# A change to a kernel

A Trainium2 kernel in Tile for eight cores. Each change is traced through the code before it is run; then its result is given, and at the end why.

## The reference

~~~python
import numpy as np
import jax
import jax.numpy as jnp
def _softmax(x, axis=-1):
    return jax.nn.softmax(x, axis=axis)
def _gelu(x):
    return jax.nn.gelu(x, approximate=True)
def _silu(x):
    return jax.nn.silu(x)
def _sigmoid(x):
    return jax.nn.sigmoid(x)
def _layernorm(x, axis=-1, eps=1e-05):
    m = jnp.mean(x, axis=axis, keepdims=True)
    v = jnp.var(x, axis=axis, keepdims=True)
    return (x - m) / jnp.sqrt(v + eps)
def _scatter_add(tgt, idx, src, axis=0):
    return tgt.at[idx].add(src)
def _segment_sum(src, seg, n):
    return jax.ops.segment_sum(src, seg, n)
kernel_name = 'mk_conv_preact_d2_conv_nhwc384_r4_81de7d'
def setup_float32(seed: int=0):
    np.random.seed(seed)
    _w = jnp.asarray
    def _rec_inputs():
        import jax
        import jax.numpy as jnp
        _gk = jax.random.key(0)
        x = -0.0001476 + 0.9999 * jax.random.normal(jax.random.fold_in(_gk, 1), (32, 56, 56, 96), jnp.float32)
        return x
    x = _rec_inputs()
    def _L0_conv_setup():
        import jax, jax.numpy as jnp
        import numpy as np
        B, H, W, C = (32, 56, 56, 96)
        HEADS, K, PAD, STRIDE = (12, 3, 1, 2)
        KK = K * K
        key = jax.random.key(0)
        ks = jax.random.split(key, 5)
        x = jax.random.normal(ks[0], (B, H, W, C), jnp.float32)
        W_v = jax.random.normal(ks[1], (C, C), jnp.float32) / np.float32(np.sqrt(C))
        W_a = jax.random.normal(ks[2], (C, KK * KK * HEADS), jnp.float32) / np.float32(np.sqrt(C))
        b_a = jnp.zeros((KK * KK * HEADS,), jnp.float32)
        W_o = jax.random.normal(ks[3], (C, C), jnp.float32) / np.float32(np.sqrt(C))
        b_o = jnp.zeros((C,), jnp.float32)
        return {'x': x, 'W_v': W_v, 'W_a': W_a, 'b_a': b_a, 'W_o': W_o, 'b_o': b_o}
    _L0_conv_all = _L0_conv_setup()
    _L0_conv_in = {k: v for k, v in _L0_conv_all.items() if k in ('W_v', 'W_a', 'b_a', 'W_o', 'b_o')}
    del _L0_conv_all
    def _L1_conv_setup():
        import jax, jax.numpy as jnp
        import numpy as np
        from jax import lax
        key = jax.random.key(0)
        k1, k2 = jax.random.split(key)
        x = jax.random.normal(k1, (16, 28, 28, 96), dtype=jnp.float32)
        w = jax.random.normal(k2, (3, 3, 96, 1), dtype=jnp.float32)
        return {'x': x, 'w': w}
    _L1_conv_all = _L1_conv_setup()
    _L1_conv_in = {k: v for k, v in _L1_conv_all.items() if k in ('w',)}
    del _L1_conv_all
    return {'x': x, 'L0_conv_W_v': _L0_conv_in['W_v'], 'L0_conv_W_a': _L0_conv_in['W_a'], 'L0_conv_b_a': _L0_conv_in['b_a'], 'L0_conv_W_o': _L0_conv_in['W_o'], 'L0_conv_b_o': _L0_conv_in['b_o'], 'L1_conv_w': _L1_conv_in['w']}
def reference_float32(x, L0_conv_W_v, L0_conv_W_a, L0_conv_b_a, L0_conv_W_o, L0_conv_b_o, L1_conv_w):
    import jax
    import jax.numpy as jnp
    def _L0_conv_ref(x, W_v, W_a, b_a, W_o, b_o):
        import jax, jax.numpy as jnp
        import numpy as np
        B, H, W, C = (32, 56, 56, 96)
        HEADS, K, PAD, STRIDE = (12, 3, 1, 2)
        KK = K * K
        b, hh, ww, c = x.shape
        hd = c // HEADS
        h, w = (-(-hh // STRIDE), -(-ww // STRIDE))
        scale = hd ** (-0.5)
        ii = (jnp.arange(h) * STRIDE)[:, None] + jnp.arange(K)
        jj = (jnp.arange(w) * STRIDE)[:, None] + jnp.arange(K)
        v = x @ W_v
        v_pad = jnp.pad(v, ((0, 0), (PAD, PAD), (PAD, PAD), (0, 0)))
        v_patch = v_pad[:, ii[:, :, None, None], jj[None, None, :, :], :]
        v_un = v_patch.transpose(0, 1, 3, 2, 4, 5).reshape(b, h * w, KK, HEADS, hd).transpose(0, 3, 1, 2, 4)
        x_pool = x.reshape(b, h, STRIDE, w, STRIDE, c).mean(axis=(2, 4))
        a = x_pool @ W_a + b_a
        a = a.reshape(b, h * w, HEADS, KK, KK).transpose(0, 2, 1, 3, 4)
        a = jax.nn.softmax(a * scale, axis=-1)
        out = jnp.einsum('bnpqk,bnpkd->bnpqd', a, v_un)
        out = out.transpose(0, 2, 3, 1, 4).reshape(b, h, w, K, K, c).transpose(0, 1, 3, 2, 4, 5)
        folded = jnp.zeros((b, hh + 2 * PAD, ww + 2 * PAD, c), x.dtype)
        folded = folded.at[:, ii[:, :, None, None], jj[None, None, :, :], :].add(out)
        y = folded[:, PAD:PAD + hh, PAD:PAD + ww, :]
        return y @ W_o + b_o
    def _L1_conv_ref(x, w):
        import jax, jax.numpy as jnp
        import numpy as np
        from jax import lax
        kh, kw, C, mult = w.shape
        w_clip = jnp.clip(w, -1.0, 1.0)
        binary_kernel = w_clip + lax.stop_gradient(jnp.sign(w_clip) - w_clip)
        k = binary_kernel.reshape(kh, kw, 1, C * mult)
        out = lax.conv_general_dilated(x, k, window_strides=(1, 1), padding='SAME', rhs_dilation=(1, 1), dimension_numbers=('NHWC', 'HWIO', 'NHWC'), feature_group_count=C)
        return out
    def _gn(v, G=32, eps=1e-05):
        B_, H_, W_, C_ = v.shape
        g = v.reshape(B_, H_, W_, G, C_ // G)
        m = jnp.mean(g, axis=(1, 2, 4), keepdims=True)
        s = jnp.var(g, axis=(1, 2, 4), keepdims=True)
        return ((g - m) / jnp.sqrt(s + eps)).reshape(v.shape)
    def _ln_c(v, eps=1e-06):
        m = jnp.mean(v, axis=-1, keepdims=True)
        s = jnp.var(v, axis=-1, keepdims=True)
        return (v - m) / jnp.sqrt(s + eps)
    def _ln_t(v, eps=1e-05):
        m = jnp.mean(v, axis=-1, keepdims=True)
        s = jnp.var(v, axis=-1, keepdims=True)
        return (v - m) / jnp.sqrt(s + eps)
    def _to_tokens(v):
        B_, H_, W_, C_ = v.shape
        return v.reshape(B_, H_ * W_, C_)
    def _from_tokens(t, like):
        return t.reshape(like.shape)
    x = x + _L0_conv_ref(_gn(x), L0_conv_W_v, L0_conv_W_a, L0_conv_b_a, L0_conv_W_o, L0_conv_b_o)
    x = x + _L1_conv_ref(_gn(x), L1_conv_w)
    return x
_drawn_inputs = setup_float32
def setup_float32(seed=0):
    import zlib
    import numpy as np
    out = dict(_drawn_inputs(seed))
    spreads = {'L0_conv_b_a': (0.0, 0.58), 'L0_conv_b_o': (0.0, 0.1)}
    factors = {}
    for name, (base, spread) in spreads.items():
        noise = np.random.default_rng([zlib.crc32(name.encode()), seed]).standard_normal(out[name].shape)
        drawn = base * np.exp(spread * noise) if base else spread * noise
        out[name] = jnp.asarray(drawn.astype(out[name].dtype))
    for name, factor in factors.items():
        out[name] = (out[name] * factor).astype(out[name].dtype)
    return out
def setup_inputs():
    return {k: jnp.asarray(v).astype(jnp.bfloat16) for k, v in setup_float32(0).items()}
def reference(**inputs):
    out = reference_float32(**{k: v.astype(jnp.float32) for k, v in inputs.items()})
    return jax.tree.map(lambda v: v.astype(jnp.bfloat16), out)
~~~

## The kernel

This version passes the check below.

~~~python
import numpy as np
from concourse import bass, mybir
from concourse.libnrt import (
    PhysicalAddress,
    get_dma_mask_from_physical,
    logical_to_physical_core_id,
)
BF = mybir.dt.bfloat16
F32 = mybir.dt.float32
AF = mybir.ActivationFunctionType
ALU = mybir.AluOpType
NIMG = 4
TLW = 9 * 512 + 16
NE = 492
def input_shard_spec():
    return {"x": (("core_a", "core_b", "hbm"), None, None, None)}
def V(ap, off, dims, p0=None, p1=None):
    a = ap[:] if p0 is None else ap[p0:p1]
    return bass.AP(a.tensor, a.offset + off, [a.ap[0]] + [list(d) for d in dims])
def _bf(a):
    import ml_dtypes
    return np.asarray(a, dtype=ml_dtypes.bfloat16)
GUARD = True
def kernel(tc, ins, outs):
    nc = tc.nc
    x, out = ins["x"], outs[0]
    w_v, w_a, b_a = ins["L0_conv_W_v"], ins["L0_conv_W_a"], ins["L0_conv_b_a"]
    w_o, b_o, w_c = ins["L0_conv_W_o"], ins["L0_conv_b_o"], ins["L1_conv_w"]
    rbuf = [
        nc.dram_tensor(f"rbuf{n}", [7, 56, 56, 96], BF) for n in range(NIMG)
    ]
    with (
        tc.sbuf_pool(name="const", bufs=1) as cp,
        tc.sbuf_pool(name="work", bufs=1) as wp,
        tc.psum_pool(name="ps", bufs=1) as pp,
        tc.collective(
            replica_groups=[list(range(8))],
            shared_outs=[rb[:] for rb in rbuf],
            sems=NIMG,
        ) as tcc,
    ):
        X = []
        for n in range(NIMG):
            t = cp.tile([128, 14 * 192], BF, name=f"X{n}")
            nc.gpsimd.memset(t[:], 0.0)
            X.append(t)
        for n in range(NIMG):
            for ib in range(4):
                nc.sync.dma_start(
                    out=V(X[n], 0, [[192, 14], [1, 192]], 32 * ib, 32 * ib + 28),
                    in_=x[n, 14 * ib : 14 * ib + 14, :, :].rearrange(
                        "r (j two) c -> j r (two c)", two=2
                    ),
                )
        def const(name, arr, dt):
            d = nc.inline_tensor(arr, name=name + "_d")
            t = cp.tile(list(arr.shape), dt, name=name)
            nc.scalar.dma_start(out=t[:], in_=d[:, :])
            return t
        eye = np.eye(128, dtype=np.float32)
        ident = const("ident", _bf(eye), BF)
        nident = const("nident", _bf(-eye), BF)
        identf = const("identf", eye[:96, :96].copy(), F32)
        i2 = const("i2", _bf(np.concatenate([eye[:64, :64]] * 2, 0)), BF)
        grp = np.kron(np.eye(32), np.ones((3, 3))).astype(np.float32) / (56 * 56 * 3.0)
        grpm = const("grpm", grp, F32)
        mj = (np.arange(128) % 32 < 27).astype(np.float32)
        mi = (np.arange(128) < 96).astype(np.float32)
        def mask(T, last):
            m = np.ones((128, T, 9, 12), np.float32)
            m1 = np.ones((128, 4 * T * 12))
            m3 = np.ones((128, T, 2, 12))
            m2 = np.ones((128, T, 2, 12)) * mj[:, None, None, None]
            m0 = np.ones((128, T, 12)) * mj[:, None, None]
            if last:
                m3[:, T - 1] *= mi[:, None, None]
                m0[:, T - 1] *= mi[:, None]
            return np.concatenate(
                [m1, m3.reshape(128, -1), m2.reshape(128, -1), m0.reshape(128, -1)], 1
            ).astype(np.float32)
        maskt = [const("mask0", mask(4, False), F32), const("mask1", mask(3, True), F32)]
        ones = cp.tile([128, 8], BF, name="ones")
        nc.gpsimd.memset(ones[:], 1.0)
        mhalf = cp.tile([96, 1], F32, name="mhalf")
        nc.gpsimd.memset(mhalf[:], -0.5)
        wa_st = cp.tile([97, 972], BF, name="wa_st")
        nc.scalar.dma_start(out=wa_st[0:96, :], in_=w_a[:, :])
        nc.scalar.dma_start(out=wa_st[96:97, :], in_=b_a[:].unsqueeze(0))
        wa = cp.tile([97, 2 * NE], BF, name="wa")
        def wcp(dst, cnt, src):
            dims = [c for c in cnt]
            so, ss = src
            sz = 1
            ds = []
            for c in reversed(dims):
                ds.insert(0, [sz, c])
                sz *= c
            nc.vector.tensor_copy(
                out=V(wa, dst, ds), in_=V(wa_st, so, [[s, c] for s, c in zip(ss, dims)])
            )
        for qi, q in enumerate((4, 5, 7, 8)):
            wcp(qi * 108, (3, 3, 12), (q * 9, (1, 3, 81)))
        wcp(432, (2, 2, 12), (4, (1, 3, 81)))
        wcp(480, (12,), (8, (81,)))
        B0 = NE
        for qi, q in enumerate((3, 6)):
            wcp(B0 + qi * 72, (2, 3, 12), (q * 9 + 1, (1, 3, 81)))
        wcp(B0 + 144, (2, 3, 12), (27, (27, 3, 81)))
        wcp(B0 + 216, (2, 3, 12), (9, (9, 1, 81)))
        for qi, q in enumerate((1, 2)):
            wcp(B0 + 288 + qi * 72, (3, 2, 12), (q * 9 + 3, (1, 3, 81)))
        wcp(B0 + 432, (3, 12), (0, (1, 81)))
        wcp(B0 + 468, (2, 12), (3, (3, 81)))
        wv_st = cp.tile([96, 96], BF, name="wv_st")
        nc.scalar.dma_start(out=wv_st[:], in_=w_v[:, :])
        wv = cp.tile([96, 96], BF, name="wv")
        nc.vector.tensor_copy(
            out=V(wv, 0, [[12, 8], [1, 12]]), in_=V(wv_st, 0, [[1, 8], [8, 12]])
        )
        wo = cp.tile([96, 96], BF, name="wo")
        for d in range(8):
            nc.scalar.dma_start(
                out=wo[12 * d : 12 * d + 12, :],
                in_=w_o.rearrange("(h d) n -> d h n", d=8)[d],
            )
        bo_st = cp.tile([96, 1], BF, name="bo_st")
        nc.scalar.dma_start(out=bo_st[:], in_=b_o[:].unsqueeze(1))
        bo = cp.tile([96, 1], F32, name="bo")
        nc.vector.tensor_copy(out=bo[:], in_=bo_st[:])
        wc_st = cp.tile([96, 9], BF, name="wc_st")
        nc.scalar.dma_start(
            out=wc_st[:], in_=w_c.rearrange("kh kw c o -> c (kh kw o)")
        )
        wcs = cp.tile([96, 9], F32, name="wcs")
        wcn = cp.tile([96, 9], F32, name="wcn")
        nc.vector.tensor_scalar(wcs[:], wc_st[:], 0.0, None, op0=ALU.is_gt)
        nc.vector.tensor_scalar(wcn[:], wc_st[:], 0.0, None, op0=ALU.is_lt)
        nc.vector.tensor_tensor(wcs[:], wcs[:], wcn[:], op=ALU.subtract)
        diag = cp.tile([96, 10, 96], BF, name="diag")
        for t in range(9):
            nc.vector.tensor_scalar(
                diag[:, t, :], ident[0:96, 0:96], wcs[:, t : t + 1], None, op0=ALU.mult
            )
        nc.vector.tensor_copy(out=diag[:, 9, :], in_=ident[0:96, 0:96])
        def pair(name, shape, dt=BF, n=2, p=96):
            r = []
            for k in range(n):
                t = cp.tile([p] + shape, dt, name=f"{name}{k}")
                nc.gpsimd.memset(t[:], 0.0)
                r.append(t)
            return r
        xT = pair("xT", [TLW])
        xn = pair("xn", [TLW])
        x1 = pair("x1", [TLW])
        xn2 = pair("xn2", [TLW], n=1) * 2
        xp = pair("xp", [8 * 128 + 16], p=97)
        for t in xp:
            nc.gpsimd.memset(t[96:97, :], 4.0)
        VT = pair("VT", [5 * 17 * 96], p=128)
        NB = 9
        def groupstats(st, tag):
            ps = pp.tile([96, 2], F32, name="gs_ps", tag="misc", bufs=2)
            nc.tensor.matmul(ps[:], grpm[:], st[:], start=True, stop=True)
            m = wp.tile([96, 2], F32, name="gs_m", tag="gs_m", bufs=2)
            nc.vector.tensor_copy(out=m[:], in_=ps[:])
            v = wp.tile([96, 1], F32, name="gs_v", tag="gs_v", bufs=2)
            nc.vector.scalar_tensor_tensor(
                out=v[:], in0=m[:, 0:1], scalar=m[:, 0:1], in1=m[:, 1:2],
                op0=ALU.mult, op1=ALU.subtract,
            )
            nc.vector.tensor_scalar(v[:], v[:], -1.0, 1e-5, op0=ALU.mult, op1=ALU.add)
            s = wp.tile([96, 1], F32, name="gs_s", tag="gs_s", bufs=2)
            nc.gpsimd.tensor_tensor(s[:], v[:], mhalf[:], op=ALU.pow)
            t = wp.tile([96, 1], F32, name="gs_t", tag="gs_t", bufs=2)
            nc.vector.scalar_tensor_tensor(
                out=t[:], in0=m[:, 0:1], scalar=-1.0, in1=s[:],
                op0=ALU.mult, op1=ALU.mult,
            )
            return s, t
        def interior(t, i0=0, ni=7):
            return V(t, (i0 + 1) * 512 + 2, [[32, 16 * ni], [1, 28]])
        def halos(t):
            nc.vector.tensor_copy(
                out=V(t, 8 * 512, [[128, 4], [1, 96]]),
                in_=V(t, 512 + 32, [[128, 4], [1, 96]]),
            )
            nc.vector.tensor_copy(
                out=V(t, 256 + 32, [[128, 2], [1, 96]]),
                in_=V(t, 7 * 512 + 256, [[128, 2], [1, 96]]),
            )
        def stageA(n):
            b = n % 2
            Xn = X[n]
            gr = pp.tile([96, 98], F32, name="gram", tag="misc", bufs=2)
            for k in range(28):
                blk = Xn[:, k * 96 : k * 96 + 96]
                nc.tensor.matmul(gr[:, 0:96], blk, blk, start=(k == 0), stop=(k == 27))
            for k in range(28):
                blk = Xn[:, k * 96 : k * 96 + 96]
                nc.tensor.matmul(
                    gr[:, 96:98], blk, ones[:, 0:2], start=(k == 0), stop=(k == 27)
                )
            st = wp.tile([96, 2], F32, name="st", tag="st", bufs=2)
            junk = wp.tile([96, 96], F32, name="junk", tag="junkg", bufs=2)
            nc.vector.tensor_copy(out=st[:, 0:1], in_=gr[:, 96:97])
            nc.vector.scalar_tensor_tensor(
                out=junk[:], in0=gr[:, 0:96], scalar=1.0, in1=identf[:],
                op0=ALU.mult, op1=ALU.mult, accum_out=st[:, 1:2],
            )
            s, t = groupstats(st, "a")
            for h in range(4):
                ni = 2 if h < 3 else 1
                ps = pp.tile([96, 1024], BF, name="xT_ps", tag="misc", bufs=2)
                for u in range(4 * ni):
                    k = 8 * h + u
                    nc.tensor.transpose(
                        ps[:, u * 128 : u * 128 + 128],
                        Xn[:, k * 96 : k * 96 + 96],
                        ident[:],
                    )
                nc.scalar.activation(
                    interior(xT[b], 2 * h, ni),
                    V(ps, 0, [[32, 16 * ni], [1, 28]]),
                    AF.Identity,
                )
            nc.vector.tensor_scalar(
                interior(xn[b]), interior(xT[b]), s[:], t[:], op0=ALU.mult, op1=ALU.add
            )
            halos(xn[b])
            tmp = wp.tile([96, 8, 256], BF, name="ptmp", tag="ptmp", bufs=1)
            nc.vector.tensor_tensor(
                tmp[:],
                V(xn[b], 512, [[512, 8], [1, 256]]),
                V(xn[b], 512 + 256, [[512, 8], [1, 256]]),
                op=ALU.add,
            )
            nc.vector.tensor_tensor(
                V(xp[b], 0, [[128, 8], [1, 128]], 0, 96),
                tmp[:, :, 0:128],
                tmp[:, :, 128:256],
                op=ALU.add,
            )
            for R0 in range(0, 17, 5):
                nr = min(5, 17 - R0)
                ps = pp.tile([128, 2, 512], F32, name="v_ps", tag="w2", bufs=3)
                for co in range(2):
                    for r in range(nr):
                        rr = R0 + r - 1
                        ro, i2_ = rr % 2, rr // 2
                        off = (i2_ + 1) * 512 + (2 * ro + co) * 128 + 2
                        nc.tensor.matmul(
                            ps[:, co, r * 96 : r * 96 + 96],
                            xn[b][:, off : off + 128],
                            wv[:],
                            start=True, stop=True,
                        )
                nc.scalar.activation(
                    V(VT[b], 17 * 96 + R0 * 96, [[17 * 96, 2], [1, nr * 96]]),
                    ps[:, :, 0 : nr * 96],
                    AF.Identity,
                )
            S = 17 * 96
            nc.scalar.dma_start(
                out=V(VT[b], 3 * S, [[1, 2 * S]], 0, 127),
                in_=V(VT[b], S, [[1, 2 * S]], 1, 128),
            )
            nc.scalar.dma_start(
                out=V(VT[b], 0, [[1, S]], 1, 128),
                in_=V(VT[b], 2 * S, [[1, S]], 0, 127),
            )
            E = []
            for bt, (i0, T) in enumerate(((0, 4), (4, 3))):
                e = wp.tile([128, T, 2 * NE], BF, name=f"E{bt}", tag=f"E{bt}", bufs=2)
                for ti in range(T):
                    ii = i0 + ti
                    ps = pp.tile([128, 2, 512], F32, name="l_ps", tag="w2", bufs=3)
                    def S_(di, dj):
                        o = (ii + di) * 128 + 2 + dj
                        return xp[b][:, o : o + 128]
                    segs = (
                        (0, 0, 432, S_(0, 0), 0),
                        (0, 432, 60, S_(1, 1), 432),
                        (1, 0, 216, S_(0, 1), NE),
                        (1, 216, 216, S_(1, 0), NE + 216),
                        (1, 432, 60, S_(1, 1), NE + 432),
                    )
                    for k, (bk, o, w, lhs, wo_) in enumerate(segs):
                        nc.tensor.matmul(
                            ps[:, bk, o : o + w], lhs, wa[:, wo_ : wo_ + w],
                            start=(o == 0), stop=not GUARD, skip_group_check=True,
                        )
                    if GUARD:
                        M = wp.tile([128, 9 * 12], F32, name="M", tag="M", bufs=2)
                        M2 = wp.tile([128, 5 * 12], F32, name="M2", tag="M2", bufs=2)
                        Mb = wp.tile([128, 9 * 12], BF, name="Mb", tag="Mb", bufs=2)
                        def red(dst, bk, o, nq, nk):
                            nc.vector.tensor_reduce(
                                out=dst.rearrange("p (q h) -> p q h", h=12),
                                in_=V(ps, bk * 512 + o, [[nk * 12, nq], [1, 12], [12, nk]]),
                                axis=mybir.AxisListType.X,
                                op=ALU.max,
                            )
                        red(M[:, 0:48], 0, 0, 4, 9)
                        red(M[:, 48:72], 1, 0, 2, 6)
                        red(M2[:, 0:24], 1, 144, 2, 3)
                        red(M2[:, 24:48], 1, 216, 2, 3)
                        red(M[:, 72:96], 1, 288, 2, 6)
                        red(M[:, 96:108], 1, 432, 1, 5)
                        red(M2[:, 48:60], 0, 432, 1, 4)
                        nc.vector.tensor_copy(out=Mb[:, 0:48], in_=M[:, 0:48])
                        nc.vector.tensor_tensor(
                            Mb[:, 48:108], M[:, 48:108], M2[:], op=ALU.max
                        )
                        subs = (
                            (0, 0, 4, 9, 0), (0, 432, 1, 5, 96),
                            (1, 0, 2, 6, 48), (1, 144, 2, 3, 48),
                            (1, 216, 2, 3, 72), (1, 288, 2, 6, 72),
                            (1, 432, 1, 5, 96),
                        )
                        for bk, o, nq, nk, mo in subs:
                            nc.tensor.matmul(
                                V(ps, bk * 512 + o, [[nk * 12, nq], [12, nk], [1, 12]]),
                                nident[:],
                                V(Mb, mo, [[12, nq], [0, nk], [1, 12]]),
                                start=False, stop=True, skip_group_check=True,
                            )
                    nc.scalar.activation(
                        e[:, ti, :].rearrange("p (b f) -> p b f", b=2),
                        ps[:, :, 0:NE],
                        AF.Exp,
                        scale=float(0.25 * 8.0 ** -0.5),
                    )
                dn = pp.tile([128, 512], F32, name="den", tag="misc", bufs=2)
                TS = 2 * NE
                o1, o3, o2, o0 = 0, 48 * T, 72 * T, 96 * T
                regs = (
                    (o1, 4, 108, [(k * 12) for k in range(9)], None),
                    (o3, 2, 72, [NE + 288 + k * 12 for k in range(6)],
                     (36, [NE + 216 + k * 12 for k in range(3)])),
                    (o2, 2, 72, [NE + k * 12 for k in range(6)],
                     (36, [NE + 144 + k * 12 for k in range(3)])),
                    (o0, 1, 0, [432 + k * 12 for k in range(4)]
                     + [NE + 432 + k * 12 for k in range(5)], None),
                )
                for ro_, nq, qs, offs, extra in regs:
                    lst = [(o, qs) for o in offs]
                    if extra:
                        lst += [(o, extra[0]) for o in extra[1]]
                    for k, (o, q_) in enumerate(lst):
                        nc.tensor.matmul(
                            dn[:, ro_ : ro_ + T * nq * 12].rearrange(
                                "p (t q h) -> p t q h", t=T, q=nq
                            ),
                            ident[:],
                            V(e, o, [[TS, T], [q_, nq], [1, 12]]),
                            start=(k == 0), stop=(k == len(lst) - 1),
                            skip_group_check=True,
                        )
                rf = wp.tile([128, 432], F32, name="rf", tag="rf", bufs=1)
                r = wp.tile([128, 432], BF, name="r", tag="r", bufs=2)
                W = 108 * T
                nc.vector.reciprocal(out=rf[:, 0:W], in_=dn[:, 0:W])
                nc.vector.tensor_tensor(
                    r[:, 0:W], rf[:, 0:W], maskt[bt][:], op=ALU.mult
                )
                def norm(o, nq, nk, ro_):
                    if nq > 1:
                        for t_ in range(T):
                            ap = V(e, t_ * TS + o, [[nk * 12, nq], [12, nk], [1, 12]])
                            nc.vector.tensor_tensor(
                                ap, ap,
                                V(r, ro_ + t_ * nq * 12, [[12, nq], [0, nk], [1, 12]]),
                                op=ALU.mult,
                            )
                    else:
                        ap = V(e, o, [[TS, T], [12, nk], [1, 12]])
                        nc.vector.tensor_tensor(
                            ap, ap, V(r, ro_, [[12, T], [0, nk], [1, 12]]), op=ALU.mult
                        )
                norm(0, 4, 9, o1)
                norm(432, 1, 4, o0)
                norm(NE, 2, 6, o2)
                norm(NE + 144, 2, 3, o2)
                norm(NE + 216, 2, 3, o3)
                norm(NE + 288, 2, 6, o3)
                norm(NE + 432, 1, 5, o0)
                def addto(od, dd, os_, ds):
                    a = V(e, od, dd)
                    nc.vector.tensor_tensor(a, a, V(e, os_, ds), op=ALU.add)
                addto(108 + 72, [[TS, T], [216, 2], [1, 36]],
                      NE + 144, [[TS, T], [36, 2], [1, 36]])
                addto(216 + 24, [[TS, T], [36, 6], [1, 12]],
                      NE + 216, [[TS, T], [12, 6], [1, 12]])
                addto(324 + 96, [[TS, T], [1, 12]], NE + 432, [[TS, T], [1, 12]])
                addto(NE + 72 + 24, [[TS, T], [36, 2], [1, 12]],
                      NE + 444, [[TS, T], [12, 2], [1, 12]])
                addto(NE + 288 + 72 + 48, [[TS, T], [1, 24]],
                      NE + 468, [[TS, T], [1, 24]])
                E.append(e)
            return E
        def stageB(n, E):
            b = n % 2
            VTb = VT[b]
            S = 17 * 96
            sums = wp.tile([96, 7], F32, name="x1s", tag="x1s", bufs=2)
            for ii in range(7):
                e, ti = (E[0], ii) if ii < 4 else (E[1], ii - 4)
                eo = ti * 2 * NE
                PR = wp.tile([128, 64 * 96 + 32], BF, name="PR", tag="PR", bufs=2)
                nc.gpsimd.memset(PR[:, 64 * 96 :], 0.0)
                r0 = 2 * ii * 96
                def prod(po, nq, ncc, nr, cs0, rofs, eofs):
                    w = ncc * nr * 96
                    for q in range(nq):
                        nc.vector.tensor_tensor(
                            V(PR, po + q * w, [[nr * 96, ncc], [12, nr * 8], [1, 12]])
                            if False
                            else V(PR, po + q * w, [[96, ncc * nr], [12, 8], [1, 12]]),
                            V(VTb, cs0 * S + r0 + rofs * 96, [[S, ncc], [1, nr * 96]]),
                            V(e, eo + eofs + q * ncc * nr * 12,
                              [[12, ncc * nr], [0, 8], [1, 12]]),
                            op=ALU.mult,
                        )
                prod(0, 4, 3, 3, 0, 0, 0)
                prod(3456, 2, 2, 3, 3, 0, NE)
                prod(3456 + 1152, 2, 3, 2, 0, 3, NE + 288)
                prod(3456 + 2304, 1, 2, 2, 3, 3, 432)
                lists = (
                    [k for k in range(0, 9)],
                    [k for k in range(9, 18)] + [36 + k for k in range(6)],
                    [k for k in range(18, 27)] + [48 + k for k in range(6)],
                    [k for k in range(27, 36)] + [42 + k for k in range(6)]
                    + [54 + k for k in range(6)] + [60 + k for k in range(4)],
                )
                ps = pp.tile([128, 2, 512], F32, name="y_ps", tag="w2", bufs=3)
                for cls, lst in enumerate(lists):
                    for k, pk in enumerate(lst):
                        for r in range(2):
                            nc.tensor.matmul(
                                ps[:, r, cls * 64 : cls * 64 + 64],
                                PR[64 * r : 64 * r + 64, pk * 96 : pk * 96 + 128],
                                i2[64 * r : 64 * r + 64, :],
                                start=(k == 0), stop=(k == len(lst) - 1),
                                tile_position=(64 * r, 0),
                                skip_group_check=True,
                            )
                yT = wp.tile([96, 512], BF, name="yT", tag="yT", bufs=2)
                nc.scalar.activation(
                    V(yT, 0, [[64, 2], [128, 4], [1, 64]]),
                    V(ps, 0, [[512, 2], [64, 4], [1, 64]], 0, 96),
                    AF.Identity,
                )
                px = pp.tile([96, 512], F32, name="px", tag="misc", bufs=2)
                nc.tensor.matmul(px[:], wo[:], yT[:], start=True, stop=False)
                o = (ii + 1) * 512 + 2
                nc.tensor.matmul(
                    px[:], ident[0:96, 0:96], xT[b][:, o : o + 512],
                    start=False, stop=True,
                )
                nc.scalar.activation(
                    interior(x1[b], ii, 1),
                    V(px, 0, [[32, 16], [1, 28]]),
                    AF.Identity,
                    bias=bo[:],
                    accum_out=sums[:, ii : ii + 1],
                )
            return sums
        def stageC(n, sums):
            b = n % 2
            st = wp.tile([96, 2], F32, name="st2", tag="st", bufs=2)
            nc.vector.tensor_reduce(
                out=st[:, 0:1], in_=sums[:], axis=mybir.AxisListType.X, op=ALU.add
            )
            nc.scalar.activation(
                interior(xn2[b]), interior(x1[b]), AF.Square, accum_out=st[:, 1:2]
            )
            s, t = groupstats(st, "c")
            nc.vector.tensor_scalar(
                interior(xn2[b]), interior(x1[b]), s[:], t[:], op0=ALU.mult, op1=ALU.add
            )
            halos(xn2[b])
            ob = wp.tile([128, 7 * 384], BF, name="ob", tag="ob", bufs=2)
            for h in range(4):
                ni = 2 if h < 3 else 1
                ps = pp.tile([128, 2, 512], F32, name="c_ps", tag="w2", bufs=3)
                for u in range(ni):
                    ii = 2 * h + u
                    for ro in range(2):
                        for co in range(2):
                            dst = ps[:, u, (2 * ro + co) * 96 : (2 * ro + co) * 96 + 96]
                            for tap in range(10):
                                if tap < 9:
                                    dr, dc = tap // 3 - 1, tap % 3 - 1
                                    r_, c_ = ro + dr, co + dc
                                    o = (
                                        (ii + 1 + r_ // 2) * 512
                                        + (2 * (r_ % 2) + c_ % 2) * 128
                                        + 2 + c_ // 2
                                    )
                                    src = xn2[b]
                                else:
                                    o = (ii + 1) * 512 + (2 * ro + co) * 128 + 2
                                    src = x1[b]
                                nc.tensor.matmul(
                                    dst, src[:, o : o + 128], diag[:, tap, :],
                                    start=(tap == 0), stop=(tap == 9),
                                )
                nc.scalar.activation(
                    ob[:, 2 * h * 384 : (2 * h + ni) * 384].rearrange(
                        "p (u f) -> p u f", u=ni
                    ),
                    ps[:, 0:ni, 0:384],
                    AF.Identity,
                )
            return ob
        def obv(ob, ib):
            return V(ob, 0, [[192, 14], [1, 192]], 32 * ib, 32 * ib + 28)
        def send(n, ob):
            for ib in range(4):
                nc.sync.dma_start(
                    out=out[n, 14 * ib : 14 * ib + 14, :, :].rearrange(
                        "r (j two) c -> j r (two c)", two=2
                    ),
                    in_=obv(ob, ib),
                )
            for arm in tc.SwitchCoreId([mybir.EngineType.Pool], n=256):
                rank = arm.logical % 8
                dst = logical_to_physical_core_id(
                    arm.logical - rank, arm.node_id_4 & 1, trn_type="TRN2"
                )
                if rank == 0:
                    if n == 0:
                        tcc.wait_entry_barrier(synchronizes=[rbuf[0][:]])
                else:
                    pa = PhysicalAddress.from_phys(dst)
                    mask = get_dma_mask_from_physical(arm.pa.phys, dst)
                    for ib in range(4):
                        tcc.remote_dma(
                            rbuf[n][rank - 1, 14 * ib : 14 * ib + 14, :, :].rearrange(
                                "r (j two) c -> j r (two c)", two=2
                            ),
                            obv(ob, ib),
                            remote_sem=tcc.sems[n],
                            pid=pa.pnc,
                            routing_id=pa.rid,
                            dma_engine_mask=mask,
                        )
        def recv(n):
            for arm in tc.SwitchCoreId(
                [mybir.EngineType.Pool, mybir.EngineType.SP], n=256
            ):
                rank = arm.logical % 8
                me = arm.pa.phys
                if rank == 0:
                    total = 0
                    for r in range(1, 8):
                        src = logical_to_physical_core_id(
                            arm.logical + r, arm.node_id_4 & 1, trn_type="TRN2"
                        )
                        total += 4 * bin(get_dma_mask_from_physical(src, me)).count("1")
                    tcc.wait_inc(tcc.sems[n], total, acquire=[rbuf[n][:]])
                    for r in range(1, 8):
                        nc.sync.dma_start(
                            out=out[4 * r + n].rearrange("a b c -> a (b c)"),
                            in_=rbuf[n][r - 1].rearrange("a b c -> a (b c)"),
                        )
        Es, sm = {}, {}
        Es[0] = stageA(0)
        Es[1] = stageA(1)
        for n in range(NIMG):
            sm[n] = stageB(n, Es[n])
            ob = stageC(n, sm[n])
            send(n, ob)
            if n + 2 < NIMG:
                Es[n + 2] = stageA(n + 2)
            if n > 0:
                recv(n - 1)
        recv(NIMG - 1)
~~~

## The check

Each version is built for the chip and then run in the instruction-level simulator with its race detector on. The run must end, and the outputs must be finite and agree with the reference within bounds. A version can fail by a data race, a semaphore race, a deadlock, NaN or inf, wrong values, a read of memory that it has not written, or a refusal by the build. The simulator fills memory that was never written with NaN and refuses most reads of bytes that still belong to an earlier tile. Tile gives a tile its slot at its first write; tiles of one tag take their slots in the order in which the code first writes them, while other ready work may be reordered; a deadlock over slots is found when the kernel is built. The race detector takes semaphore waits and drains, with what follows from them, as order. Queue order serves between TensorE's matmuls and transposes, except in the row-tile case below; on another engine it does not order a compute instruction's write after an earlier compute instruction's read, whatever the distance. It also counts as data races, when nothing orders them, two engines on one PSUM bank and 32-partition quadrant, reads included; two matmuls from different row tiles of one tiling mode into one bank and quadrant; and two Pool instructions in which different Q7 cores both read or both write the same 16 partitions, the cores being counted from each operand's start partition. A wait on an engine's compute instruction covers its earlier compute instructions. Most reads of SBUF or PSUM bytes last written under another tensor's name are refused, padding included.

## Change 1, to the kernel above

~~~diff
--- before.py
+++ after.py
@@ -20,7 +20,7 @@
 def _bf(a):
     import ml_dtypes
     return np.asarray(a, dtype=ml_dtypes.bfloat16)
-GUARD = True
+GUARD = False
 def kernel(tc, ins, outs):
     nc = tc.nc
     x, out = ins["x"], outs[0]
@@ -42,11 +42,11 @@
         X = []
         for n in range(NIMG):
             t = cp.tile([128, 14 * 192], BF, name=f"X{n}")
-            nc.gpsimd.memset(t[:], 0.0)
+            nc.vector.memset(t[:], 0.0)
             X.append(t)
         for n in range(NIMG):
             for ib in range(4):
-                nc.sync.dma_start(
+                (nc.sync if n or ib % 2 else nc.scalar).dma_start(
                     out=V(X[n], 0, [[192, 14], [1, 192]], 32 * ib, 32 * ib + 28),
                     in_=x[n, 14 * ib : 14 * ib + 14, :, :].rearrange(
                         "r (j two) c -> j r (two c)", two=2
@@ -66,20 +66,10 @@
         grpm = const("grpm", grp, F32)
         mj = (np.arange(128) % 32 < 27).astype(np.float32)
         mi = (np.arange(128) < 96).astype(np.float32)
-        def mask(T, last):
-            m = np.ones((128, T, 9, 12), np.float32)
-            m1 = np.ones((128, 4 * T * 12))
-            m3 = np.ones((128, T, 2, 12))
-            m2 = np.ones((128, T, 2, 12)) * mj[:, None, None, None]
-            m0 = np.ones((128, T, 12)) * mj[:, None, None]
-            if last:
-                m3[:, T - 1] *= mi[:, None, None]
-                m0[:, T - 1] *= mi[:, None]
-            return np.concatenate(
-                [m1, m3.reshape(128, -1), m2.reshape(128, -1), m0.reshape(128, -1)], 1
-            ).astype(np.float32)
-        maskt = [const("mask0", mask(4, False), F32), const("mask1", mask(3, True), F32)]
-        ones = cp.tile([128, 8], BF, name="ones")
+        big = 1.0e18
+        bigj = const("bigj", _bf(np.diag(big * (1.0 - mj))), BF)
+        bigi = const("bigi", _bf(np.diag(big * (1.0 - mi))), BF)
+        ones = cp.tile([128, 192], BF, name="ones")
         nc.gpsimd.memset(ones[:], 1.0)
         mhalf = cp.tile([96, 1], F32, name="mhalf")
         nc.gpsimd.memset(mhalf[:], -0.5)
@@ -136,27 +126,38 @@
         nc.vector.tensor_scalar(wcs[:], wc_st[:], 0.0, None, op0=ALU.is_gt)
         nc.vector.tensor_scalar(wcn[:], wc_st[:], 0.0, None, op0=ALU.is_lt)
         nc.vector.tensor_tensor(wcs[:], wcs[:], wcn[:], op=ALU.subtract)
-        diag = cp.tile([96, 10, 96], BF, name="diag")
-        for t in range(9):
-            nc.vector.tensor_scalar(
-                diag[:, t, :], ident[0:96, 0:96], wcs[:, t : t + 1], None, op0=ALU.mult
-            )
-        nc.vector.tensor_copy(out=diag[:, 9, :], in_=ident[0:96, 0:96])
+        diag = cp.tile([128, 10, 64], BF, name="diag")
+        nc.gpsimd.memset(diag[96:128, :, :], 0.0)
+        for p0, p1 in ((0, 64), (64, 96)):
+            for t in range(9):
+                nc.vector.tensor_scalar(
+                    diag[p0:p1, t, :], i2[p0:p1, :], wcs[p0:p1, t : t + 1], None,
+                    op0=ALU.mult,
+                )
+            nc.vector.tensor_copy(out=diag[p0:p1, 9, :], in_=i2[p0:p1, :])
         def pair(name, shape, dt=BF, n=2, p=96):
             r = []
             for k in range(n):
                 t = cp.tile([p] + shape, dt, name=f"{name}{k}")
-                nc.gpsimd.memset(t[:], 0.0)
                 r.append(t)
             return r
-        xT = pair("xT", [TLW])
+        S = 17 * 96
         xn = pair("xn", [TLW])
-        x1 = pair("x1", [TLW])
-        xn2 = pair("xn2", [TLW], n=1) * 2
+        x1 = pair("x1", [TLW], p=128)
+        xn2 = pair("xn2", [TLW], p=128)
         xp = pair("xp", [8 * 128 + 16], p=97)
-        for t in xp:
-            nc.gpsimd.memset(t[96:97, :], 4.0)
-        VT = pair("VT", [5 * 17 * 96], p=128)
+        VT = pair("VT", [5 * S], p=128)
+        PRs = pair("PR", [64 * 96 + 32], p=128)
+        for k in range(2):
+            nc.vector.memset(xn[k][:], 0.0)
+            nc.gpsimd.memset(xp[k][96:97, :], 4.0)
+            nc.gpsimd.memset(xp[k][0:96, 1024:], 0.0)
+            nc.gpsimd.memset(V(VT[k], 0, [[1, S]], 0, 1), 0.0)
+            nc.gpsimd.memset(V(VT[k], 3 * S, [[1, 2 * S]], 96, 128), 0.0)
+            nc.gpsimd.memset(PRs[k][:, 64 * 96 :], 0.0)
+        for k in range(2):
+            nc.gpsimd.memset(x1[k][:], 0.0)
+            nc.gpsimd.memset(xn2[k][:], 0.0)
         NB = 9
         def groupstats(st, tag):
             ps = pp.tile([96, 2], F32, name="gs_ps", tag="misc", bufs=2)
@@ -178,15 +179,15 @@
             )
             return s, t
         def interior(t, i0=0, ni=7):
-            return V(t, (i0 + 1) * 512 + 2, [[32, 16 * ni], [1, 28]])
+            return V(t, (i0 + 1) * 512 + 2, [[32, 16 * ni], [1, 28]], 0, 96)
         def halos(t):
             nc.vector.tensor_copy(
-                out=V(t, 8 * 512, [[128, 4], [1, 96]]),
-                in_=V(t, 512 + 32, [[128, 4], [1, 96]]),
+                out=V(t, 8 * 512, [[128, 4], [1, 96]], 0, 96),
+                in_=V(t, 512 + 32, [[128, 4], [1, 96]], 0, 96),
             )
             nc.vector.tensor_copy(
-                out=V(t, 256 + 32, [[128, 2], [1, 96]]),
-                in_=V(t, 7 * 512 + 256, [[128, 2], [1, 96]]),
+                out=V(t, 256 + 32, [[128, 2], [1, 96]], 0, 96),
+                in_=V(t, 7 * 512 + 256, [[128, 2], [1, 96]], 0, 96),
             )
         def stageA(n):
             b = n % 2
@@ -219,13 +220,12 @@
                         ident[:],
                     )
                 nc.scalar.activation(
-                    interior(xT[b], 2 * h, ni),
+                    interior(xn[b], 2 * h, ni),
                     V(ps, 0, [[32, 16 * ni], [1, 28]]),
                     AF.Identity,
-                )
-            nc.vector.tensor_scalar(
-                interior(xn[b]), interior(xT[b]), s[:], t[:], op0=ALU.mult, op1=ALU.add
-            )
+                    bias=t[:],
+                    scale=s[:],
+                )
             halos(xn[b])
             tmp = wp.tile([96, 8, 256], BF, name="ptmp", tag="ptmp", bufs=1)
             nc.vector.tensor_tensor(
@@ -260,14 +260,15 @@
                     AF.Identity,
                 )
             S = 17 * 96
-            nc.scalar.dma_start(
-                out=V(VT[b], 3 * S, [[1, 2 * S]], 0, 127),
-                in_=V(VT[b], S, [[1, 2 * S]], 1, 128),
-            )
-            nc.scalar.dma_start(
-                out=V(VT[b], 0, [[1, S]], 1, 128),
-                in_=V(VT[b], 2 * S, [[1, S]], 0, 127),
-            )
+            for p0, p1 in ((0, 112), (112, 127)):
+                nc.sync.dma_start(
+                    out=V(VT[b], 3 * S, [[1, 2 * S]], p0, p1),
+                    in_=V(VT[b], S, [[1, 2 * S]], p0 + 1, p1 + 1),
+                )
+                nc.sync.dma_start(
+                    out=V(VT[b], 0, [[1, S]], p0 + 1, p1 + 1),
+                    in_=V(VT[b], 2 * S, [[1, S]], p0, p1),
+                )
             E = []
             for bt, (i0, T) in enumerate(((0, 4), (4, 3))):
                 e = wp.tile([128, T, 2 * NE], BF, name=f"E{bt}", tag=f"E{bt}", bufs=2)
@@ -353,30 +354,29 @@
                             ),
                             ident[:],
                             V(e, o, [[TS, T], [q_, nq], [1, 12]]),
-                            start=(k == 0), stop=(k == len(lst) - 1),
+                            start=(k == 0 and ro_ == 0), stop=(k == len(lst) - 1),
                             skip_group_check=True,
                         )
-                rf = wp.tile([128, 432], F32, name="rf", tag="rf", bufs=1)
+                W = 108 * T
+                masks = [(o2, 36 * T, bigj)]
+                if bt == 1:
+                    masks += [(o3 + 24 * (T - 1), 24, bigi), (o0 + 12 * (T - 1), 12, bigi)]
+                for mo, mw, mt in masks:
+                    nc.tensor.matmul(
+                        dn[:, mo : mo + mw], mt[:], ones[:, 0:mw],
+                        start=False, stop=True, skip_group_check=True,
+                    )
+                lf = wp.tile([128, 432], F32, name="lf", tag="lf", bufs=2)
                 r = wp.tile([128, 432], BF, name="r", tag="r", bufs=2)
-                W = 108 * T
-                nc.vector.reciprocal(out=rf[:, 0:W], in_=dn[:, 0:W])
-                nc.vector.tensor_tensor(
-                    r[:, 0:W], rf[:, 0:W], maskt[bt][:], op=ALU.mult
-                )
+                nc.scalar.activation(lf[:, 0:W], dn[:, 0:W], AF.Ln)
+                nc.scalar.activation(r[:, 0:W], lf[:, 0:W], AF.Exp, scale=-1.0)
                 def norm(o, nq, nk, ro_):
-                    if nq > 1:
-                        for t_ in range(T):
-                            ap = V(e, t_ * TS + o, [[nk * 12, nq], [12, nk], [1, 12]])
-                            nc.vector.tensor_tensor(
-                                ap, ap,
-                                V(r, ro_ + t_ * nq * 12, [[12, nq], [0, nk], [1, 12]]),
-                                op=ALU.mult,
-                            )
-                    else:
-                        ap = V(e, o, [[TS, T], [12, nk], [1, 12]])
-                        nc.vector.tensor_tensor(
-                            ap, ap, V(r, ro_, [[12, T], [0, nk], [1, 12]]), op=ALU.mult
-                        )
+                    ap = V(e, o, [[TS, T], [1, nq * nk * 12]])
+                    nc.vector.tensor_tensor(
+                        ap, ap,
+                        V(r, ro_, [[12, T * nq], [0, nk], [1, 12]]),
+                        op=ALU.mult,
+                    )
                 norm(0, 4, 9, o1)
                 norm(432, 1, 4, o0)
                 norm(NE, 2, 6, o2)
@@ -406,21 +406,17 @@
             for ii in range(7):
                 e, ti = (E[0], ii) if ii < 4 else (E[1], ii - 4)
                 eo = ti * 2 * NE
-                PR = wp.tile([128, 64 * 96 + 32], BF, name="PR", tag="PR", bufs=2)
-                nc.gpsimd.memset(PR[:, 64 * 96 :], 0.0)
+                PR = PRs[ii % 2]
                 r0 = 2 * ii * 96
                 def prod(po, nq, ncc, nr, cs0, rofs, eofs):
-                    w = ncc * nr * 96
-                    for q in range(nq):
-                        nc.vector.tensor_tensor(
-                            V(PR, po + q * w, [[nr * 96, ncc], [12, nr * 8], [1, 12]])
-                            if False
-                            else V(PR, po + q * w, [[96, ncc * nr], [12, 8], [1, 12]]),
-                            V(VTb, cs0 * S + r0 + rofs * 96, [[S, ncc], [1, nr * 96]]),
-                            V(e, eo + eofs + q * ncc * nr * 12,
-                              [[12, ncc * nr], [0, 8], [1, 12]]),
-                            op=ALU.mult,
-                        )
+                    w = nq * ncc * nr
+                    nc.vector.tensor_tensor(
+                        V(PR, po, [[1, w * 96]]),
+                        V(VTb, cs0 * S + r0 + rofs * 96,
+                          ([[0, nq]] if nq > 1 else []) + [[S, ncc], [1, nr * 96]]),
+                        V(e, eo + eofs, [[12, w], [0, 8], [1, 12]]),
+                        op=ALU.mult,
+                    )
                 prod(0, 4, 3, 3, 0, 0, 0)
                 prod(3456, 2, 2, 3, 3, 0, NE)
                 prod(3456 + 1152, 2, 3, 2, 0, 3, NE + 288)
@@ -451,12 +447,17 @@
                     AF.Identity,
                 )
                 px = pp.tile([96, 512], F32, name="px", tag="misc", bufs=2)
-                nc.tensor.matmul(px[:], wo[:], yT[:], start=True, stop=False)
-                o = (ii + 1) * 512 + 2
                 nc.tensor.matmul(
-                    px[:], ident[0:96, 0:96], xT[b][:, o : o + 512],
-                    start=False, stop=True,
-                )
+                    px[:], wo[:], yT[:], start=True, stop=False, skip_group_check=True
+                )
+                for c in range(4):
+                    k = 4 * ii + c
+                    nc.tensor.matmul(
+                        px[:, c * 128 : c * 128 + 128],
+                        X[n][:, k * 96 : k * 96 + 96],
+                        ident[:],
+                        start=False, stop=True, skip_group_check=True,
+                    )
                 nc.scalar.activation(
                     interior(x1[b], ii, 1),
                     V(px, 0, [[32, 16], [1, 28]]),
@@ -485,33 +486,39 @@
                 ps = pp.tile([128, 2, 512], F32, name="c_ps", tag="w2", bufs=3)
                 for u in range(ni):
                     ii = 2 * h + u
-                    for ro in range(2):
-                        for co in range(2):
-                            dst = ps[:, u, (2 * ro + co) * 96 : (2 * ro + co) * 96 + 96]
-                            for tap in range(10):
-                                if tap < 9:
-                                    dr, dc = tap // 3 - 1, tap % 3 - 1
-                                    r_, c_ = ro + dr, co + dc
-                                    o = (
-                                        (ii + 1 + r_ // 2) * 512
-                                        + (2 * (r_ % 2) + c_ % 2) * 128
-                                        + 2 + c_ // 2
-                                    )
-                                    src = xn2[b]
-                                else:
-                                    o = (ii + 1) * 512 + (2 * ro + co) * 128 + 2
-                                    src = x1[b]
+                    for cls in range(4):
+                        ro, co = cls // 2, cls % 2
+                        for tap in range(10):
+                            if tap < 9:
+                                dr, dc = tap // 3 - 1, tap % 3 - 1
+                                r_, c_ = ro + dr, co + dc
+                                o = (
+                                    (ii + 1 + r_ // 2) * 512
+                                    + (2 * (r_ % 2) + c_ % 2) * 128
+                                    + 2 + c_ // 2
+                                )
+                                src = xn2[b]
+                            else:
+                                o = (ii + 1) * 512 + cls * 128 + 2
+                                src = x1[b]
+                            for g in range(2):
+                                w = 64 - 32 * g
+                                d0 = (u * 4 + cls) * w
                                 nc.tensor.matmul(
-                                    dst, src[:, o : o + 128], diag[:, tap, :],
+                                    ps[:, g, d0 : d0 + w],
+                                    src[64 * g : 64 * g + 64, o : o + 128],
+                                    diag[64 * g : 64 * g + 64, tap, 0:w],
                                     start=(tap == 0), stop=(tap == 9),
+                                    tile_position=(64 * g, 0),
+                                    skip_group_check=True,
                                 )
-                nc.scalar.activation(
-                    ob[:, 2 * h * 384 : (2 * h + ni) * 384].rearrange(
-                        "p (u f) -> p u f", u=ni
-                    ),
-                    ps[:, 0:ni, 0:384],
-                    AF.Identity,
-                )
+                for g in range(2):
+                    w = 64 - 32 * g
+                    nc.scalar.activation(
+                        V(ob, 2 * h * 384 + 64 * g, [[96, 4 * ni], [1, w]]),
+                        V(ps, g * 512, [[w, 4 * ni], [1, w]]),
+                        AF.Identity,
+                    )
             return ob
         def obv(ob, ib):
             return V(ob, 0, [[192, 14], [1, 192]], 32 * ib, 32 * ib + 28)
@@ -561,8 +568,12 @@
                     tcc.wait_inc(tcc.sems[n], total, acquire=[rbuf[n][:]])
                     for r in range(1, 8):
                         nc.sync.dma_start(
-                            out=out[4 * r + n].rearrange("a b c -> a (b c)"),
-                            in_=rbuf[n][r - 1].rearrange("a b c -> a (b c)"),
+                            out=out[4 * r + n].rearrange("a b c -> (a b c)").rearrange(
+                                "(z e) -> z e", z=16
+                            ),
+                            in_=rbuf[n][r - 1].rearrange("a b c -> (a b c)").rearrange(
+                                "(z e) -> z e", z=16
+                            ),
                         )
         Es, sm = {}, {}
         Es[0] = stageA(0)
~~~

### Trace

1. Hunks in order.
 - `GUARD = False`: no max subtraction; logits matmuls get `stop=True`.
 - X memset goes to Vector; half of X[0]'s loads go to the scalar queue.
 - Masks become `bigj`, `bigi`; `ones` widens to [128,192].
 - `diag` becomes [128,10,64].
 - `pair` loses its memset; x1 and xn2 get 128 partitions, xn2 two buffers; PR becomes two const tiles; explicit memsets are added.
 - `interior` and `halos` are limited to partitions 0–95.
 - xT is dropped; ScalarE normalises straight into xn.
 - VT shift DMAs are split and moved to sync.
 - `den`: one start per bank, mask matmuls, reciprocal by Ln and Exp; `norm` and `prod` are merged.
 - The residual in `px` comes from X with ident.
 - Conv runs on two row tiles, one bank each, with two evacuations.
 - recv copies are viewed as 16 rows.

2. GUARD off. Can exp overflow or the sum be zero? The pooled normalised x has std about 0.5, W_a is scaled by 1/sqrt(96), the bias is about 0.58, and the scale is 0.354. Exponents stay small. Bank 0 columns 0–431 start and 432–491 follow with bits cleared by that start; bank 1 is 216+216+60 = 492. `ps[:, :, 0:NE]` is fully written.

3. Who writes xn, xp and VT before reads? xn is memset whole. xp: row 96 whole to 4.0, rows 0–95 columns 1024 on to 0, columns 0–1023 by the pooling add. The furthest read is 7*128+3+128 = 1027 of 1040. VT columns S..3S: `R0` 0, 5, 10, 15 gives 5+5+5+2 = 17 rows on all 128 partitions. Columns 3S..5S: DMAs write partitions 0–111 and 112–126, and the memset of 96–127 covers 127. Columns 0..S: DMAs write 1–112 and 113–127, and the memset covers 0. No byte is left out; in the second round partition 127 and partition 0 keep their zeros.

4. PR: the products write 3456+1152+1152+384 = 6144 columns; the tail 6144–6175 is memset once. The last read, `pk` = 63, ends at 6048+128 = 6176. With `PRs[ii % 2]`, ii=6 and the next image's ii=0 share tile 0; ordinary dependency tracking orders the DVE write after the PE reads.

5. Pool memsets: could different Q7 cores write the same 16 partitions? `diag[96:128]`, `xp[96:97]` and VT 96–127 start at 96, so core 0 serves partition 96.

6. ScalarE into xn: `bias=t[:]`, `scale=s[:]` are [96,1] F32, and per-partition scale and bias are legal for ACTIVATE by the Trainium skill's ScalarE page. Block and class offsets are unchanged, so pads keep the memset zeros and `halos` follows.

7. `den` bits. T=4: o1=0, o3=192, o2=288, o0=384, end 432. Only the o1, k=0 matmul has start. Does o3's first matmul add to stale data? By the Trainium skill's PSUM page that start clears the whole 2 KiB bank's bits in the written quadrants, here all four, so the later regions' first matmuls overwrite. Could o3 run ahead of o1? Every matmul reads all T rows of `e`, and each row is written by one activation; all write one bank of one tile, so they become ready together and keep code order. The mask matmuls overlap written columns, so they follow those writes and add.

8. Masks: `(o2, 36*T)` spans o2 and o0, 144 columns within `ones` 192. For T=3, `o3+48` width 24 and `o0+24` width 12 are the last `ti`, as in the removed m3 and m0. Masked sums are about 1e18 or 2e18; Ln is about 41.4 or 42.1, and exp of its negative is about 1e-18: finite and negligible. Unmasked sums are positive, so Ln raises no NaN. r was already bf16.

9. `norm`: e runs [TS,T][1,nq*nk*12], r runs [12,T*nq][0,nk][1,12]; both iterate t, q, k, h. For norm(0,4,9,o1), T=4: 4*432 = 16*9*12 = 1728. Matches. `prod`, first call: out 3456, in0 [0,4][S,3][1,288] = 3456, in1 [12,36][0,8][1,12] = 3456; three free dims at most. Different groupings with equal counts were already present in the old `prod`, whose in0 was (3,288) against (9,8,12).

10. `px`: wo starts all 512 columns. For ii=0, c=0..3, k=0..3; X block k is row 2i+ro, column parity co, so k=4*ii+class fits. X.T @ ident gives [96,128] at the class's columns, overlapping and therefore after the wo matmul. ii=6 ends at k=27, column 2688, X's width.

11. Conv operands. i2 rows 64–95 hold ones in columns 0–31, so `diag[64:96, t, 0:32]` is the wanted diagonal. Rows 96–127 of diag, x1 and xn2 are zeroed, so no NaN enters the K=64 contraction. tensor_scalar on 64–95 has both operands in the same quadrant.

12. Conv banks. Row tile g writes `ps[:, g, ...]`: do two row tiles meet in one bank? Bank 0 receives only g=0, bank 1 only g=1. Columns reach 8*64 = 512 and 8*32 = 256. Each (u,cls) group finishes ten taps before the next start in code order; a start clears bits, not finished data. A jump ahead by a group not needing halos would matter, but nothing printed moves one group into another.

13. Evacuation: ob at 2h*384+64g, [96,4ni][1,w], from g*512, [w,4ni][1,w]. At h=3, ni=1, four blocks from 2304 end at 2688. All columns 0–95 of each block are covered by 64+32.

14. recv: 56*56*96 = 301056 = 16*18816, 37,632 bytes per row, same order on both sides, still after `wait_inc`. SP carries stageA(3)'s shifts ahead of recv(0) in code, and ranks 1–7 send without awaiting rank 0's results, so no cycle arises.

15. Space: consts about 147 KB, work about 51 KB, near 193 KiB against about 208 KiB. PSUM stays 2+6 = 8 banks. `lf` with two buffers closes no slot loop. `nident` is now unread, which is harmless. `S` in stageA is assigned before use.

16. Weighing: no fault survives. The riskiest new access is the row-tiled conv reading partitions 96–127; `nc.gpsimd.memset(xn2[k][:], 0.0)` with its x1 twin and `diag[96:128]` closes its contents, and `ps[:, g, d0 : d0 + w]` closes its banks. Remaining doubt lies in matmul group order within a bank. The forecast is a pass.

Verdict before the run: it passes the check (chance of passing: 82 in 100).

### Result

The version passed the check.

## Why change 1 passed

A near version produced NaN or inf:

~~~text
concourse.bass_interp.WorkerFailure: Worker process crashed during simulation: 1 (exit code 1), 2 (exit code 1), 3 (exit code 1), 4 (exit code 1), 5 (exit code 1), 6 (exit code 1), 7 (exit code 1), 8 (exit code 1)
Worker 1 raised bass_rust.NonfiniteError: dt.float32@den_428_set:[[512, 128], [1, 432]]_acted has 10368 nonfinite elements, 18.75%
(The other workers' errors are in this exception's `raised`, and on stderr.)
~~~

From that version to this one:

~~~diff
--- before.py
+++ after.py
@@ -355,5 +355,5 @@
                             ident[:],
                             V(e, o, [[TS, T], [q_, nq], [1, 12]]),
-                            start=(k == 0), stop=(k == len(lst) - 1),
+                            start=(k == 0 and ro_ == 0), stop=(k == len(lst) - 1),
                             skip_group_check=True,
                         )
~~~

The riskiest place is `den`, where four sums share one PSUM bank and matmuls with `start=False` now add masks afterwards. The rule is on the Trainium skill's PSUM page: a start clears the written bits of the whole bank in the quadrants written, not the data, and a later matmul without start overwrites where the bit is clear.

`start=(k == 0 and ro_ == 0)` clears once, before `o1`. The later regions find clear bits and overwrite. Nothing clears them again, so the masks add.

The near version has `start=(k == 0)`. The start of `o0` clears the bits of the finished `o2` sums. The mask matmul over `(o2, 36 * T)` then overwrites `o2`, leaving 0 on every partition where `bigj` is zero, and `AF.Ln` of 0 is not finite. The count fits exactly: T=4 gives `o2` 24*4 = 96 columns, 27 of every 32 partitions gives 108, and 96*108 = 10368 of 128*432 = 55296, or 18.75%. `o0` has set its own bits again, so its mask adds.

The kernel before change 1 also had `start=(k == 0)`. It was protected because no matmul returned to a finished region; the masks were multiplied in after the reciprocal.

The trace in hindsight. The forecast was right. Step 7 decided it: "Only the o1, k=0 matmul has start", with the bank-wide clear and the masks adding over written columns. Step 8's finite Ln depends on that. Recomputed from the code: `den` offsets 192, 288, 384 and end 432; mask width 144; the VT rows; 6144 PR columns; the conv columns 512 and 256; and the space sum of about 193 KiB. Step 7's claim that the matmuls "become ready together and keep code order", and step 12's that no group jumps ahead, rested on the scheduler rather than on a printed line. The pass settles both doubts for this build in the simulator; the chip was not run.

To carry over. When a change adds matmuls with `start=False` onto regions of a shared PSUM bank that are already summed, check that no other region's start comes between in that bank and quadrant, since it clears their bits and turns the add into an overwrite.
